# A change to a kernel

A Trainium2 kernel in raw Bass. Each change is traced through the code before it is run; then its result is given, and at the end why.

## The inputs

From the reference program:

~~~python
kernel_name = 'mk_macaron_d1_jaxref_r4_f051a0'
_drawn_inputs = setup_inputs
def setup_inputs(seed: int=0):
    np.random.seed(seed)
    _w = jnp.asarray
    def _L0_attn_setup():
        import jax, jax.numpy as jnp
        import numpy as np
        B, T, D = (2, 512, 512)
        QH, KVH = (16, 4)
        HD = D // QH
        def rotate_half(x):
            d = x.shape[-1] // 2
            return jnp.concatenate([-x[..., d:], x[..., :d]], axis=-1)
        def rope_tables(head_dim, seq_len, theta=10000.0):
            freqs = 1.0 / theta ** (jnp.arange(0, head_dim, 2, dtype=jnp.float32) / head_dim)
            t = jnp.arange(seq_len, dtype=jnp.float32)
            ang = t[:, None] * freqs[None, :]
            cos = jnp.tile(jnp.cos(ang), (1, 2))
            sin = jnp.tile(jnp.sin(ang), (1, 2))
            return (cos, sin)
        def apply_rope(x, cos, sin):
            c = cos[None, None, :, :]
            s = sin[None, None, :, :]
            return x * c + rotate_half(x) * s
        key = jax.random.key(seed)
        kx, kq, kk, kv, ko = jax.random.split(key, 5)
        scale = D ** (-0.5)
        return {'x': jax.random.normal(kx, (B, T, D), dtype=jnp.float32), 'wq': jax.random.normal(kq, (D, D), dtype=jnp.float32) * scale, 'wk': jax.random.normal(kk, (D, KVH * HD), dtype=jnp.float32) * scale, 'wv': jax.random.normal(kv, (D, KVH * HD), dtype=jnp.float32) * scale, 'wo': jax.random.normal(ko, (D, D), dtype=jnp.float32) * scale}
    _L0_attn_in = _L0_attn_setup()
    def _L0_ffn_setup():
        import jax, jax.numpy as jnp
        import numpy as np
        N_EXPERTS = 8
        TOP_K = 2
        D_MODEL = 512
        D_FF = 256
        BATCH, SEQ = (2, 512)
        def _trunc_normal(key, shape, fan_in):
            std = jnp.sqrt(1.0 / 3.0) / jnp.sqrt(float(fan_in))
            return jax.random.truncated_normal(key, -2.0, 2.0, shape, dtype=jnp.float32) * std
        key = jax.random.key(seed)
        kx, kr, k1, k2, k3 = jax.random.split(key, 5)
        x = jax.random.normal(kx, (BATCH, SEQ, D_MODEL), dtype=jnp.float32)
        router_w = jax.random.uniform(kr, (N_EXPERTS, D_MODEL), dtype=jnp.float32, minval=-1.0, maxval=1.0) / jnp.sqrt(float(D_MODEL))
        w1 = _trunc_normal(k1, (N_EXPERTS, D_MODEL, D_FF), D_MODEL)
        w2 = _trunc_normal(k2, (N_EXPERTS, D_MODEL, D_FF), D_MODEL)
        w3 = _trunc_normal(k3, (N_EXPERTS, D_FF, D_MODEL), D_FF)
        return {'x': x, 'router_w': router_w, 'w1': w1, 'w2': w2, 'w3': w3}
    _L0_ffn_in = _L0_ffn_setup()
    _d = {'L0_attn_x': _L0_attn_in['x'], 'L0_attn_wq': _L0_attn_in['wq'], 'L0_attn_wk': _L0_attn_in['wk'], 'L0_attn_wv': _L0_attn_in['wv'], 'L0_attn_wo': _L0_attn_in['wo'], 'L0_ffn_router_w': _L0_ffn_in['router_w'], 'L0_ffn_w1': _L0_ffn_in['w1'], 'L0_ffn_w2': _L0_ffn_in['w2'], 'L0_ffn_w3': _L0_ffn_in['w3']}
    _x0 = _d['L0_attn_x']
    _d['L0_attn_x'] = jax.random.normal(jax.random.fold_in(jax.random.key(seed), 1), (1, 2048, 512), dtype=_x0.dtype)
    del _x0
    return _d
def setup_inputs(seed=0):
    import zlib
    import numpy as np
    out = dict(_drawn_inputs(seed))
    spreads = {}
    factors = {}
    for name, (base, spread) in spreads.items():
        noise = np.random.default_rng([zlib.crc32(name.encode()), seed]).standard_normal(out[name].shape)
        drawn = base * np.exp(spread * noise) if base else spread * noise
        out[name] = jnp.asarray(drawn.astype(out[name].dtype))
    for name, factor in factors.items():
        out[name] = (out[name] * factor).astype(out[name].dtype)
    return out
~~~

## The kernel

This version passes the check below. Parts that the changes do not touch are left out, as marked.

~~~python
from contextlib import ExitStack
import concourse.bass as bass
from concourse import mybir
P = 128
T = 2048
D = 512
NT = T // P
NE = 8
FF = 256
NJ = 39
QH = 16
HD = 32
KVH = 4
NB = 4
BQ = 512
NG = 4
KT = 4 * NB
# ... lines 18 to 21 left out
U32 = mybir.dt.uint32
ALU = mybir.AluOpType
ACT = mybir.ActivationFunctionType
# ... lines 25 to 37 stand in the diff
CBW = 768
KB1 = 1024
BASE = 16640
Q0 = BASE
Q1 = Q0 + 32 * KB1
Q2 = Q0 + 64 * KB1
Q3 = Q0 + 96 * KB1
A_K = Q0 + 128 * KB1
A_V = A_K + 32 * KB1
A_T = A_V + 8 * KB1
E_SMALL = A_V + 2752
E_BIG = E_SMALL + 8000
KEEP = 222912
END = 229344
class Sems:
    def __init__(self, nc, ctx):
        self.nc, self.ctx, self.made = nc, ctx, {}
# ... lines 55 to 60 left out
        self.sem, self.n = sem, 0
    def up(self):
        self.n += 1
        return self.n
class Area:
    def __init__(self, nc, at, end):
        self.nc, self.at, self.end = nc, at, end
    def __call__(self, name, shape, dt=F32):
        n = 2 if dt == BF16 else 4
        for d in shape[1:]:
            n *= d
        t = self.nc.alloc_sbuf_tensor_at(name, shape, dt, offset=self.at)
        self.at += -(-n // 32) * 32
        assert self.at <= self.end, (name, self.at, self.end)
        return t
# ... lines 76 to 79 left out
    def set_banks(self, ids, at=0):
# ... lines 81 to 95 left out
    R.st = small(f"st{f}", [P, 4, 6])
# ... lines 97 to 101 left out
def weight_memory(nc, f, at_hi, at_up, at_down):
    W = Box()
# ... lines 104 to 107 left out
    W.K = nc.alloc_sbuf_tensor_at(f"KF{f}", [P, C_ZERO], F32, offset=A_V)
    return W
def route_memory(nc, f):
# ... lines 111 to 114 left out
    small = Area(nc, E_SMALL, E_BIG)
    r.IF = small(f"IF{f}", [P, 2, NT])
    r.OH = small(f"OH{f}", [P, 2, NT, NE])
    r.A = small(f"A{f}", [P, NT, NE], BF16)
    r.cm = small(f"cm{f}", [P, NE, 16])
    r.tl = small(f"tl{f}", [P, NE])
    r.c8 = small(f"c8{f}", [P, NE, NE])
    r.ba = small(f"ba{f}", [P, NE])
    r.en = small(f"en{f}", [P, NE])
    r.SL = small(f"SL{f}", [P, NT, NE])
    r.SF = small(f"SF{f}", [P, 2 * NT])
    r.SI = small(f"SI{f}", [P, 2 * NT], I32)
    r.HI = small(f"HI{f}", [P, 2, 2 * NT], I32)
    r.HF = small(f"HF{f}", [P, 2, 2 * NT])
    r.cj = small(f"cj{f}", [P, NJ, NE])
    r.EF = small(f"EF{f}", [P, NJ])
    r.EI = small(f"EI{f}", [P, NJ], I32)
    r.wd = small(f"wd{f}", [P, 4, NT])
# ... lines 133 to 138 stand in the diff
    return r
def expert_memory(nc, f):
    x = Box()
    t = Area(nc, E_BIG, KEEP)
    x.XG = t(f"XG{f}", [P, NG, D])
    x.XH = t(f"XH{f}", [P, D], F32R)
    x.XL = t(f"XL{f}", [P, D], F32R)
# ... lines 146 to 149 left out
    x.DH = t(f"DH{f}", [P, 2, D], F32R)
    x.DL = t(f"DL{f}", [P, 2, D], F32R)
    x.Y = t(f"Y{f}", [P, 3, D])
    return x
# ... lines 154 to 160 stand in the diff
    g.NM = keep("NM", [P, 16])
    g.M2 = keep("M2", [P, 4, 2, 4], F32R)
    g.mT = nc.alloc_sbuf_tensor_at("mT", [8, BQ], F32R, offset=keep.at)
    g.SM = keep("SM", [P, BQ])
    g.ones = keep("ones", [P, HD])
    g.ident = g.Kc[:, C_ID:C_ID + P]
    low = Area(nc, Q0, Q2)
    g.X = low("X0", [P, NT, D])
    g.R0 = router_memory(0, low, low, 2)
    g.W = [weight_memory(nc, 0, Q0, Q2, A_K), weight_memory(nc, 1, Q3, Q1, Q0)]
    g.r = [route_memory(nc, f) for f in range(2)]
    g.x = [expert_memory(nc, f) for f in range(2)]
    g.Qs = [nc.alloc_sbuf_tensor_at(f"Qs{b}", [P, QH, BQ], F32R, offset=Q0 + 32 * KB1 * b) for b in range(NB)]
    g.Ks = nc.alloc_sbuf_tensor_at("Ks", [P, KVH, T], F32R, offset=A_K)
    g.V = nc.alloc_sbuf_tensor_at("V", [P, NT, P], F32, offset=A_V)
    p = g.p = Box()
    t = Area(nc, A_T, KEEP)
    p.WQ = t("WQ", [P, 4, 768])
    p.X = t("XA", [P, 3, D])
    p.cs = t("cs", [P, 3, 64])
    p.xT = t("xTA", [P, D])
    p.t1 = t("t1", [P, 640])
    p.t2 = t("t2", [P, 640])
    p.N = t("NA", [P, 20, 96], F32R)
# ... lines 185 to 190 stand in the diff
    p.XH = late("XHA", [P, 2, D], F32R)
    p.XL = late("XLA", [P, 2, D], F32R)
    a = g.a = Box()
    t = Area(nc, A_T, KEEP)
    a.P4 = [t(f"P4{i}", [P, 4, BQ]) for i in range(2)]
    ot0 = t("OT0", [P, 4, BQ])
    a.WO = t("WO", [P, 4, D])
    a.R = t("R", [P, 4, 4])
    low = Area(nc, Q0, Q1)
    a.XO = low("XO", [P, 4, D])
    a.OTs = [ot0, low("OT1", [P, 4, BQ])]
    g.R1 = router_memory(1, low, t, 1)
    big = Area(nc, Q1, Q2)
    a.P4 += [big(f"P4{i}", [P, 4, BQ]) for i in range(2, 4)]
    a.CH = [big(f"CH{i}", [P, 4, BQ]) for i in range(2)]
def dve_stats(g, R, x4, c):
    ins = g.nc.vector.bn_stats(R.st[:, c, :], x4[:, c, :])
    ins.then_inc(g.dv.sem, 1)
    g.dv.up()
def dve_solve(g, R, c0, c1, k):
    s, dve, dv, sm = g.s, g.nc.vector, g.dv, R.sm
    dve.wait_ge(dv.sem, dv.n)
    for c in range(c0, c1):
        dve.bn_aggr(R.mv[:, c, :], R.st[:, c, :]).then_inc(dv.sem, 1)
        dv.up()
    var, sd, y, t = (sm[:, j, c0:c1] for j in range(4))
    dve.wait_ge(dv.sem, dv.n)
    dve.tensor_scalar(var, R.mv[:, c0:c1, 1], 1e-5, None, ALU.add).then_inc(s(f"var{R.f}"), 1)
    dve.wait_ge(s(f"sd{R.f}"), k + 1)
    dve_newton(g, var, sd, y, t)
def dve_newton(g, var, sd, y, t):
    dve, dv = g.nc.vector, g.dv
    dve.reciprocal(y, sd).then_inc(dv.sem, 1)
    dve.wait_ge(dv.sem, dv.up())
    dve.tensor_tensor(t, y, y, ALU.mult).then_inc(dv.sem, 1)
    dve.wait_ge(dv.sem, dv.up())
    dve.tensor_tensor(t, t, var, ALU.mult).then_inc(dv.sem, 1)
    dve.wait_ge(dv.sem, dv.up())
    dve.tensor_scalar(t, t, -0.5, 1.5, ALU.mult, ALU.add).then_inc(dv.sem, 1)
    dve.wait_ge(dv.sem, dv.up())
    dve.tensor_tensor(y, y, t, ALU.mult).then_inc(dv.sem, 1)
    dve.wait_ge(dv.sem, dv.up())
# ... lines 233 to 236 left out
def dve_room(g, R, q):
    s, dve, old = g.s, g.nc.vector, q - R.nx
    if old >= 0:
        dve.wait_ge(s(f"xst{R.f}_{old % R.nx}"), 16 * (old // R.nx + 1))
        bank, use = g.ring.where[("turn", R.f, 4 * old + 3)]
        dve.wait_ge(s(f"full{bank}"), use + 1)
def dve_scale(g, R, q, x4, c):
    o = 4 * q % (4 * R.nx)
    g.nc.vector.tensor_scalar(R.XN[:, o + c, :], x4[:, c, :], R.mv[:, c, 0:1], R.sm[:, 2, c:c + 1],
                              ALU.subtract, ALU.mult).then_inc(g.s(f"xn{R.f}"), 1)
def sp_store_xn(g, R, q):
    s, sp = g.s, g.nc.sync
    o = 4 * q % (4 * R.nx)
    sp.wait_ge(s(f"xn{R.f}"), 4 * q + 4)
    sp.dma_start(g.xnd[R.f][512 * q:512 * q + 512, :].rearrange("(i p) d -> p i d", p=P),
                 R.XN[:, o:o + 4, :]).then_inc(s(f"xst{R.f}_{q % R.nx}"), 16)
# ... lines 253 to 257 left out
def pe_turn(g, R, i):
    s, pe = g.s, g.nc.tensor
    pe.wait_ge(s(f"xn{R.f}"), i + 1)
    if i == 0:
        pe.wait_ge(s("const"), 32)
# ... lines 263 to 299 left out
def dve_best(g, R, q):
    s, dve, dv = g.s, g.nc.vector, g.dv
    bank, use = g.ring.where[("best", R.f, q)]
    dve.wait_ge(s(f"full{bank}"), use + 1)
    for c in range(4):
        dve.max(R.M8[:, 4 * q + c, :], bk(g, bank)[:, 32 * c:32 * c + NE]).then_inc(dv.sem, 1)
        dv.up()
    dve.wait_ge(dv.sem, dv.n)
# ... lines 308 to 316 left out
def sp_first(g):
    s, sp, d = g.s, g.nc.sync, g.d
    x = d["L0_attn_x"].rearrange("b t d -> (b t) d")
    for q in range(4):
        if q:
            sp.dma_start(g.X[:, 4 * q:4 * q + 4, :],
                         x[512 * q:512 * q + 512, :].rearrange("(i p) d -> p i d", p=P)).then_inc(s(f"x{q}"), 16)
        else:
# ... lines 325 to 331 stand in the diff
    sp.dma_start(g.W[0].K[:], d["consts"][:, 0:C_ZERO]).then_inc(s("kf0"), 16)
    for q in range(4):
        sp_store_xn(g, g.R0, q)
# ... lines 335 to 377 left out
def load_up(g, f, eng, lo, hi):
    for e in ORDER[f][lo:hi]:
        for h, w in enumerate((g.d["L0_ffn_w1"], g.d["L0_ffn_w2"])):
            eng.dma_start(
                g.W[f].WR[:, e * 2048:e * 2048 + 2048].rearrange("p (k h f) -> p k h f", k=4, h=2)[:, :, h, :],
                w[e].rearrange("(k p) f -> p k f", p=P)).then_inc(g.s(f"up{f}_{e}"), 16)
# ... lines 384 to 387 left out
def act_high(g, f, i):
    s, act, e = g.s, g.nc.scalar, ORDER[f][i]
    c = slice(e * 2048, e * 2048 + 2048)
    act.wait_ge(s(f"up{f}_{e}"), 32)
    act.copy(g.W[f].WH[:, c], g.W[f].WR[:, c]).then_inc(s(f"hi{f}"), 1)
# ... lines 393 to 396 left out
def pool_low(g, f, i):
    s, pool = g.s, g.nc.gpsimd
    pool.wait_ge(s(f"hi{f}"), i + 1)
    low_part(g, f, i, pool).then_inc(s(f"lop{f}"), 1)
def dve_low(g, f, i):
    s, dve = g.s, g.nc.vector
    dve.wait_ge(s(f"hi{f}"), i + 1)
    low_part(g, f, i, dve).then_inc(s(f"lov{f}"), 1)
def dve_route(g, f, R, low_in_between):
    s, dve = g.s, g.nc.vector
    K, r = g.W[f].K, g.r[f]
    M8, I8 = R.M8, R.I8
    rt = Count(s(f"route{f}"))
# ... lines 410 to 412 left out
    dve.tensor_tensor(r.wd[:, 0, :], M8[:, :, 1], M8[:, :, 0], ALU.subtract).then_inc(rt.sem, 1)
# ... lines 414 to 417 left out
    dve.tensor_tensor(r.OH[:], K[:, C_IOTA:C_IOTA + NE].unsqueeze(1).unsqueeze(1).to_broadcast([P, 2, NT, NE]),
                      r.IF[:].unsqueeze(3).to_broadcast([P, 2, NT, NE]), ALU.is_equal).then_inc(rt.sem, 1)
    dve.wait_ge(rt.sem, rt.up())
    dve.tensor_tensor(r.A[:], r.OH[:, 0, :, :], r.OH[:, 1, :, :], ALU.add).then_inc(rt.sem, 1)
    out["A"] = rt.up()
    dve.wait_ge(s(f"count{f}"), 1)
    dve.tensor_tensor(r.cm[:], bk(g, 1)[:, 0:NE].unsqueeze(2).to_broadcast([P, NE, 16]),
                      K[:, C_THR:C_THR + 16].unsqueeze(1).to_broadcast([P, NE, 16]), ALU.is_gt).then_inc(rt.sem, 1)
    dve.wait_ge(rt.sem, rt.up())
    dve.tensor_reduce(r.tl[:], r.cm[:], AX.X, ALU.add).then_inc(rt.sem, 1)
    dve.wait_ge(rt.sem, rt.up())
    dve.tensor_tensor(r.c8[:], K[:, C_TRI8:C_TRI8 + 64].rearrange("p (a b) -> p a b", b=NE),
                      r.tl[:].unsqueeze(1).to_broadcast([P, NE, NE]), ALU.mult).then_inc(rt.sem, 1)
    dve.wait_ge(rt.sem, rt.up())
    dve.tensor_reduce(r.ba[:], r.c8[:], AX.X, ALU.add).then_inc(rt.sem, 1)
    dve.wait_ge(rt.sem, rt.up())
    dve.wait_ge(s(f"rank{f}"), 1)
    dve.scalar_tensor_tensor(
        out=r.SL[:], in0=r.ba[:].unsqueeze(1).to_broadcast([P, NT, NE]), scalar=128.0,
        in1=bk(g, 0)[:, 0:P].rearrange("p (i e) -> p i e", e=NE), op0=ALU.mult, op1=ALU.add).then_inc(rt.sem, 1)
    dve.wait_ge(rt.sem, rt.up())
    for k in range(2):
        dve.tensor_tensor(r.OH[:, k], r.SL[:], r.OH[:, k], ALU.mult).then_inc(rt.sem, 1)
        rt.up()
    dve.wait_ge(rt.sem, rt.n)
    dve.tensor_reduce(r.SF[:].rearrange("p (k i) -> p k i", k=2), r.OH[:], AX.X, ALU.add).then_inc(rt.sem, 1)
# ... lines 444 to 447 left out
    dve.tensor_scalar(r.HI[:, 1, :], r.SI[:], 127, None, ALU.bitwise_and).then_inc(rt.sem, 1)
# ... lines 449 to 452 left out
    dve.tensor_scalar(r.wd[:, 2, :], r.wd[:, 1, :], 1.0, None, ALU.add).then_inc(rt.sem, 1)
# ... lines 454 to 456 left out
    dve.tensor_tensor(r.wd[:, 0, :], r.wd[:, 1, :], r.wd[:, 3, :], ALU.mult).then_inc(rt.sem, 1)
    dve.tensor_scalar(r.WV[:, 0, :], r.wd[:, 3, :], 0.5, None, ALU.mult)
    dve.wait_ge(rt.sem, rt.up())
# ... lines 460 to 472 stand in the diff
        for q in range(2 * h, 2 * h + 2):
            dve.tensor_tensor(r.LL[:, 8 * q:8 * q + 8, :], iot.unsqueeze(1).to_broadcast([P, 8, P]),
                              r.HF[:, 1, 8 * q:8 * q + 8].unsqueeze(2).to_broadcast([P, 8, P]),
# ... lines 476 to 478 left out
    dve.tensor_tensor(r.en[:], r.ba[:], r.tl[:], ALU.add).then_inc(rt.sem, 1)
    dve.wait_ge(rt.sem, rt.up())
    dve.tensor_tensor(r.cj[:], K[:, C_IOTAJ:C_IOTAJ + NJ * NE].rearrange("p (j e) -> p j e", e=NE),
                      r.en[:].unsqueeze(1).to_broadcast([P, NJ, NE]), ALU.is_ge).then_inc(rt.sem, 1)
    dve.wait_ge(rt.sem, rt.up())
    dve.tensor_reduce(r.EF[:], r.cj[:], AX.X, ALU.add).then_inc(rt.sem, 1)
# ... lines 485 to 488 left out
    out["EI"] = rt.up()
    dve.wait_ge(s(f"slots{f}"), 1)
# ... lines 491 to 500 stand in the diff
    return out
def act_route(g, f):
# ... lines 503 to 505 left out
def pe_route(g, f):
    s, pe, r, at = g.s, g.nc.tensor, g.r[f], g.routed[f]
    one = g.KB[:, CB_ONE:CB_ONE + P]
    pe.wait_ge(s(f"route{f}"), at["A"])
# ... lines 510 to 513 left out
    for i in range(NT - 1):
        ins = pe.matmul(bk(g, 0)[:, (i + 1) * NE:P].rearrange("p (i e) -> p i e", e=NE), one,
                        r.A[:, i:i + 1, :].to_broadcast([P, NT - 1 - i, NE]), start=False, stop=(i == NT - 2))
    ins.then_inc(s(f"rank{f}"), 1)
    for q in range(4):
        pe.wait_ge(s(f"route{f}"), at["LL", q])
        for n in range(8 * q, 8 * q + 8):
            ins = pe.matmul(bk(g, 2)[:, 0:3 * NJ], r.LL[:, n, :], r.HV[:, n, :, :].rearrange("p v j -> p (v j)"),
# ... lines 522 to 535 stand in the diff
        pool.indirect_dma_start(
            out=x.XG[:, j % NG, :], out_offset=None, in_=g.xnd[f][:, :],
            in_offset=bass.IndirectOffsetOnAxis(ap=r.TK[:, j:j + 1], axis=0)).then_inc(s(f"xg{f}_{j % NG}"), 16)
    pool.wait_ge(s(f"route{f}"), g.routed[f]["DI"])
    nx = (g.R0, g.R1)[f].nx
    for n in range(nx):
        pool.wait_ge(s(f"xst{f}_{n}"), 16 * (4 // nx))
    for j in range(NG - 1):
        gather(j)
    for j in range(NJ + 1):
        if j + NG - 1 < NJ:
# ... lines 547 to 559 stand in the diff
    low = (4, 4) if f == 0 else (7, 1)
    ev = [None] * NJ
    def transp(j):
        pe.wait_ge(s(f"xg{f}_{j % NG}"), 16 * (j // NG + 1))
        if j:
            pe.wait_ge(s("xl"), b + j)
        else:
            pe.wait_ge(s(f"route{f}"), g.routed[f]["DI"])
# ... lines 568 to 570 left out
    def up(j):
        if j == 0:
            pe.wait_ge(s(f"route{f}"), g.routed[f]["EI"])
            pe.wait_ge(s(f"hi{f}"), NE)
        ev[j] = pe.value_load(r.EI[0:1, j:j + 1], min_val=0, max_val=NE - 1)
        pe.wait_ge(s("xh"), b + j + 1)
        if j >= 2:
            pe.wait_ge(s("gg"), b + j - 1)
        for n, (part, w) in enumerate(((x.XH, W.WH), (x.XH, W.WL), (x.XL, W.WH))):
            if n == 1:
                if j == 0:
                    pe.wait_ge(s(f"lop{f}"), low[0])
                    pe.wait_ge(s(f"lov{f}"), low[1])
                pe.wait_ge(s("xl"), b + j + 1)
            for k in range(4):
                ins = pe.matmul(bk(g, 2 + j % 2), part[:, k * P:k * P + P],
                                w[:, bass.ds(ev[j] * 2048 + k * 512, 512)], start=(n == 0 and k == 0),
                                stop=(n == 2 and k == 3))
        ins.then_inc(s("h"), 1)
# ... lines 590 to 624 left out
def act_experts(g, f):
# ... lines 626 to 642 left out
    def split(j):
# ... lines 644 to 647 left out
        for k in range(2):
            act.copy(x.DH[:, k, :], W.W3[:, bass.ds(e * 1024 + k * 512, 512)]).then_inc(s("dh"), 1)
# ... lines 650 to 659 left out
def dve_experts(g, f):
# ... lines 661 to 663 left out
    def low(j):
        dve.wait_ge(s("xh"), b + j + 1)
        dve.tensor_tensor(x.XL[:], bk(g, 0), XHf, ALU.subtract).then_inc(s("xl"), 1)
    def gate(j):
# ... lines 668 to 670 left out
        dve.tensor_tensor(x.GG[:], x.G1[:], bk(g, 2 + j % 2)[:, FF:2 * FF], ALU.mult).then_inc(s("gg"), 1)
    def turned(j):
# ... lines 673 to 675 left out
        dve.tensor_tensor(x.GL[:], bk(g, 1)[:, 0:FF], GHf, ALU.subtract).then_inc(s("gl"), 1)
    def split(j):
        e = dve.value_load(r.EI[0:1, j:j + 1], min_val=0, max_val=NE - 1)
        for k in range(2):
            dve.wait_ge(s("dh"), bd + 2 * j + k + 1)
            ins = dve.tensor_tensor(x.DL[:, k, :], W.W3[:, bass.ds(e * 1024 + k * 512, 512)], DHf[:, k, :],
                                    ALU.subtract)
        ins.then_inc(s("dl"), 1)
    def weigh(j):
        dve.wait_ge(s("yp"), b + j + 1)
        if j >= 3:
            dve.wait_ge(*added(g, f, j - 3))
        dve.tensor_scalar(x.Y[:, j % 3, :], bk(g, 4 + j % 2), r.DW[:, j:j + 1], None, ALU.mult).then_inc(s("y"), 1)
    dve.wait_ge(s(f"route{f}"), g.routed[f]["DI"])
    low(0)
    for j in range(NJ + 1):
# ... lines 692 to 697 left out
        if j + 1 < NJ:
            low(j + 1)
        if j >= 1:
# ... lines 701 to 717 stand in the diff
    s, pe = g.s, g.nc.tensor
    _, G, h, c, k = key
    b = G // 4
    n = BQ if k < b else (c + 1) * P
    bank = pe_take(g, key)
    pe.matmul(bk(g, bank)[:, 0:n], g.Qs[b][0:96, G % 4 * 4 + h, c * P:c * P + P], g.Ks[0:96, G % 4, k * BQ:k * BQ + n],
              start=True, stop=True).then_inc(s(f"full{bank}"), 1)
def dve_top(g, key):
    s, dve = g.s, g.nc.vector
    _, G, h, c, k = key
    b = G // 4
    n = BQ if k < b else (c + 1) * P
# ... lines 730 to 732 left out
    if k < b:
        dve.tensor_reduce(dst, bk(g, bank)[:, 0:n], AX.X, ALU.max).then_inc(s(f"free{bank}"), 1)
    else:
        dve.tensor_tensor_reduce(
            out=bk(g, bank)[:, 0:n], in0=bk(g, bank)[:, 0:n], in1=g.KB[:, CB_MASK + BQ - n:CB_MASK + BQ], scale=1.0,
            scalar=-3.0e38, op0=ALU.add, op1=ALU.max, accum_out=dst).then_inc(s(f"free{bank}"), 1)
def dve_found(g, G):
    s, dve, dv = g.s, g.nc.vector, g.dv
# ... lines 741 to 743 left out
    dve.tensor_reduce(g.NM[:], g.PM[:, G % 2, :, 0:G // 4 + 1], AX.X, ALU.max, negate=True).then_inc(dv.sem, 1)
    dve.wait_ge(dv.sem, dv.up())
# ... lines 746 to 749 left out
    dve.tensor_copy(g.M2[:, :, 0, :], nm).then_inc(dv.sem, 1)
    dve.wait_ge(dv.sem, dv.up())
    dve.tensor_tensor(g.M2[:, :, 1, :], nm, M2f[:, :, 0, :], ALU.subtract).then_inc(s("m2"), 1)
# ... lines 753 to 766 left out
def act_shared(g, key):
    at = g.shared.index(key)
    if at == 0:
        return
    kind, G = g.shared[at - 1]
    if kind == "found":
        g.nc.scalar.wait_ge(g.s("md"), 16 * G + 16)
# ... lines 774 to 776 left out
def sp_found(g, G):
    s, sp, md = g.s, g.nc.sync, g.md[G]
    bank, use = g.ring.where[("found", G)]
    h = G % 4 * 4
    sp.wait_ge(s(f"free{bank}"), use + 1)
    sp.dma_start(md, g.mT[:].bitcast(F32)).then_inc(s("md"), 16)
    sp.wait_ge(s("md"), 16 * G + 16)
    sp.dma_start(g.Qs[G // 4][96:98, h:h + 4, :].bitcast(F32), md.rearrange("(a h) n -> a h n", a=2)).then_inc(s(f"top{G}"), 16)
def in_parts(i):
    return 1 <= i < 14
def project_plan(g):
    ring = g.ring
    ring.set_banks([5, 6, 7])
    ahead = [key for G in range(4) for key in tops_of(G)]
# ... lines 791 to 813 left out
    g.shared = [("found", G) for G in range(4)]
def turned_from_n(g, i):
    bank, use = g.ring.where[("stack", i, 4)]
# ... lines 817 to 863 stand in the diff
        dve.wait_ge(dv.sem, dv.up())
        dve.tensor_scalar(p.sm[:, 0:1], p.mv[:, b, 1:2], 1e-5, None, ALU.add).then_inc(s("pvar"), 1)
    def scale(i):
# ... lines 867 to 870 left out
        dve.tensor_scalar(p.X[:, b, :], p.X[:, b, :], p.mv[:, b, 0:1], y, ALU.subtract, ALU.mult).then_inc(s("pxn"), 1)
    def low(i):
# ... lines 873 to 875 left out
        dve.tensor_tensor(p.XL[:, i % 2, :], bk(g, 4), p.XH[:, i % 2, :].bitcast(F32), ALU.subtract).then_inc(s("pxl"), 1)
    def rope_split(i):
# ... lines 878 to 880 left out
        turn = lambda lo: p.cs[:, b, lo:lo + 16].unsqueeze(1).to_broadcast([P, 20, 16])
# ... lines 882 to 887 left out
        dve.tensor_tensor(hd(p.t2[:])[:, :, 16:32], qk[:, :, 0:16], turn(48), ALU.mult).then_inc(s("rope"), 1)
        dve.wait_ge(s("rope"), i + 1)
        dve.tensor_tensor(p.t1[:], p.t1[:], p.t2[:], ALU.add).then_inc(s("rsum"), 1)
# ... lines 891 to 899 left out
        dve.tensor_tensor(p.N[:, 0:16, 64:96], r[:, 0:16, :], Nf[:, 0:16, 0:32], ALU.subtract)
        dve.tensor_tensor(p.N[:, 16:20, 32:64], r[:, 16:20, :], Nf[:, 16:20, 0:32], ALU.subtract).then_inc(s("pN"), 1)
# ... lines 902 to 905 left out
    for i in range(NT + 1):
        for _, key in g.fill[i]:
            dve_top(g, key)
        for G in g.found[i]:
# ... lines 910 to 913 left out
            rope_split(i)
def act_project(g):
# ... lines 916 to 922 stand in the diff
    def turned(i):
        act.wait_ge(s("paT"), i + 1)
# ... lines 925 to 927 left out
    def stack(i):
        for q in range(5):
# ... lines 930 to 932 left out
            if q < 4:
                dst = g.Qs[i // 4][0:96, 4 * q:4 * q + 4, (i % 4) * P:(i % 4) * P + P]
            else:
                dst = g.Ks[0:96, :, i * P:i * P + P]
            act.copy(dst, src).then_inc(s(f"free{bank}"), 1)
    def doubled(i):
# ... lines 939 to 947 left out
        act.copy(p.N[:, 16:20, :].rearrange("p h (a d) -> p h a d", d=HD)[:, :, 0:3:2, :],
                 r[:, 16:20, :].unsqueeze(2).to_broadcast([P, 4, 2, HD])).then_inc(s("ndup"), 1)
# ... lines 950 to 964 left out
        for G in g.found[i]:
# ... lines 966 to 1033 left out
        for G in g.found[i]:
# ... lines 1035 to 1040 left out
ADDED = ((), (), (0, 1, 3, 4, 6), (0, 1, 3, 4, 6, 7, 9))
# ... lines 1042 to 1047 left out
def link_with(n):
    G, k = TILES[n]
    at = ADDED[G // 4].index(k)
# ... lines 1051 to 1058 left out
def attend_plan(g):
# ... lines 1060 to 1065 left out
    for n, (G, k) in enumerate(TILES):
        b = G // 4
        for j in range(4):
            at = 4 * n + j
# ... lines 1070 to 1109 left out
    plan += [("weigh", len(TILES) - 1), ("out", 15), ("xo", 3), ("xob", 3), ("up1", 4), ("tsum", 15), ("even", 15)]
# ... lines 1111 to 1119 left out
    for step in plan:
        if step[0] in ("top", "proj", "tsum", "even", "found"):
            ring.take(step)
        elif step[0] in ("turn", "logits", "best"):
            ring.take((step[0], 1, step[1]))
        if step[0] == "out":
            g.shared.append(("tsum", step[1]))
        elif step[0] == "foundcopy":
# ... lines 1128 to 1134 stand in the diff
def pe_attend(g):
    s, pe, a, ident = g.s, g.nc.tensor, g.a, g.ident
    all_projected(g, pe.wait_ge)
    def score(n, j):
        G, k = TILES[n]
        o, i = first(G // 4, k), 4 * n + j
        if k == 0 and j == 0:
            pe.wait_ge(s(f"top{G}"), 16)
        if i >= 3:
            pe.wait_ge(s("exp"), i - 2)
        pe.matmul(bk(g, i % 3)[:, o:BQ], g.Ks[0:98, G % 4, k * P:k * P + P], g.Qs[G // 4][0:98, G % 4 * 4 + j, o:BQ],
                  start=True, stop=True).then_inc(s("score"), 1)
    def weigh(n):
        G, k = TILES[n]
# ... lines 1149 to 1154 left out
        for h in range(4):
            ins = pe.matmul(bk(g, 3)[32 * h:32 * h + 32, o:BQ], g.V[:, k, q * HD:q * HD + HD],
                            a.P4[buffer_of(n)][:, h, o:BQ], start=(k == 0), stop=last)
        ins.then_inc(s("weigh"), 1)
        if last and ADDED[b]:
            pe.wait_ge(s("link"), LINKS[n - k + ADDED[b][-1]] + 1)
            for h in range(4):
                ins = pe.matmul(bk(g, 4)[32 * h:32 * h + 32, :], g.ones[:], a.CH[G % 2][:, h, :], start=False, stop=False)
# ... lines 1163 to 1186 left out
    def proj(key):
        _, b, c = key
# ... lines 1189 to 1205 left out
        kind = step[0]
# ... lines 1207 to 1226 left out
def act_attend(g):
# ... lines 1228 to 1230 left out
    def exp(n, j):
        G, k = TILES[n]
# ... lines 1233 to 1240 left out
        act.activation(a.P4[buffer_of(n)][:, j, o:BQ], bk(g, i % 3)[:, o:BQ], ACT.Exp, scale=scale).then_inc(s("exp"), 1)
# ... lines 1242 to 1252 left out
        kind = step[0]
# ... lines 1254 to 1267 left out
def pool_attend(g):
# ... lines 1269 to 1271 left out
        G, k = TILES[n]
# ... lines 1273 to 1276 left out
    def link(n):
        G, k = TILES[n]
        b = G // 4
        new = k == ADDED[b][1]
        to, one = a.CH[G % 2], a.P4[buffer_of(n)]
# ... lines 1282 to 1286 left out
        for h in range(4):
            pool.wait_ge(s("exp"), 4 * n + h + 1)
            ins = pool.tensor_tensor(to[:, h, :], two[:, h, :], one[:, h, :], ALU.add)
        ins.then_inc(s("link"), 1)
    for step in g.plan:
# ... lines 1292 to 1294 left out
                mask(n)
            if n in LINKS:
                link(n)
# ... lines 1298 to 1304 stand in the diff
def dve_attend(g):
    s, dve, a = g.s, g.nc.vector, g.a
    all_projected(g, dve.wait_ge)
    def add(key):
        _, b, c = key
# ... lines 1310 to 1313 left out
        dve.tensor_tensor(a.XO[:, c, :], bk(g, bank), a.XO[:, c, :], ALU.add).then_inc(s(f"free{bank}"), 1)
# ... lines 1315 to 1325 left out
    def even(key):
        G = key[1]
# ... lines 1328 to 1331 left out
        if G < 15:
            dve.tensor_tensor(o, o, bk(g, bank), ALU.mult).then_inc(s(f"free{bank}"), 1)
# ... lines 1334 to 1338 left out
    for step in g.plan:
        kind = step[0]
# ... lines 1341 to 1358 left out
        elif kind == "norm1":
# ... lines 1360 to 1365 left out
            dve_scale(g, g.R1, 3, a.XO, c)
        elif kind == "logits":
            dve_logits(g, g.R1, step[1])
        elif kind == "best":
            dve_best(g, g.R1, step[1])
def sp_attend(g):
    s, sp, d, a = g.s, g.nc.sync, g.d, g.a
    all_projected(g, sp.wait_ge)
    sp.dma_start(a.WO[:], d["L0_attn_wo"].rearrange("(k p) n -> p k n", p=P)).then_inc(s("wo"), 16)
    def rows(t, b):
        return t[BQ * b:BQ * b + BQ, :].rearrange("(i p) d -> p i d", p=P)
    for step in g.plan:
        kind, b = step[0], step[1] if len(step) > 1 else None
        if kind == "foundcopy":
            sp_found(g, b)
        elif kind == "xo":
            sp.wait_ge(s("score"), 64)
# ... lines 1383 to 1389 stand in the diff
            sp.dma_start(rows(g.out, b), a.XO[:]).then_inc(s("stored"), 16)
        elif kind == "scale" and step[2] == 3:
            sp_store_xn(g, g.R1, b)
        elif kind == "norm1" and b == 3:
            sp_store_xn(g, g.R1, 3)
        elif kind == "up1":
            if b:
                sp.wait_ge(s("weigh"), len(TILES))
                sp.wait_ge(s("sum"), len(SUMMED))
                sp.dma_start(g.W[1].K[:], d["consts"][:, 0:C_ZERO]).then_inc(s("kf1"), 16)
# ... lines 1400 to 1403 left out
    s, sp = g.s, g.nc.sync
# ... lines 1405 to 1408 left out
def build(nc, d, out):
    ctx = ExitStack()
    with ctx:
        g = Box()
        g.nc, g.d, g.out = nc, d, out
        g.s = s = Sems(nc, ctx)
# ... lines 1415 to 1423 stand in the diff
        first_plan(g)
        project_plan(g)
# ... lines 1426 to 1428 left out
        pe, act, dve, pool, sp = nc.tensor, nc.scalar, nc.vector, nc.gpsimd, nc.sync
# ... lines 1430 to 1444 left out
        for n in range(2):
            act.wait_ge(s(f"xst0_{n}"), 32)
# ... lines 1447 to 1461 stand in the diff
        sp_attend(g)
        pool_attend(g)
# ... lines 1464 to 1471 left out
        for e in range(4, NE):
            act_high(g, 1, e)
# ... lines 1474 to 1498 stand in the diff
    from concourse import mybir as mb
    kb = np.zeros((P, CBW), np.float32)
    kb[:, CB_U:CB_U + P] = np.triu(np.ones((P, P)), 1)
    kb[:, CB_ONE:CB_ONE + P] = 1.0
    kb[:, CB_MASK + 384:CB_MASK + 512] = np.triu(np.full((P, P), -1e30), 1)
    return kb.astype(mb.dt.np(mb.dt.bfloat16))
def rope_table():
    import numpy as np
    fr = np.float32(1.0) / np.float32(10000.0) ** (np.arange(0, HD, 2, dtype=np.float32) / np.float32(HD))
    ang = np.arange(T, dtype=np.float32)[:, None] * fr[None, :].astype(np.float32)
    c, s = np.cos(ang), np.sin(ang)
    return np.concatenate([c, c, -s, s], axis=1).astype(np.float32)
def router_rows(w):
    import numpy as np
    r = np.zeros((D, HD), np.float32)
    r[:, 0:NE] = np.asarray(w).T
    return r
def kernel(**inputs):
    import numpy as np
# ... lines 1518 to 1531 left out
~~~

## The check

Each version is built for the chip and then run in the instruction-level simulator with its race detector on. The run must end, and the outputs must be finite and agree with the reference within bounds. A version can fail by a data race, a semaphore race, a deadlock, NaN or inf, wrong values, a read of memory that it has not written, or a refusal by the build. The simulator fills memory that was never written with NaN and refuses most reads of bytes that still belong to an earlier tile.

## Change 1, to the kernel above

~~~diff
--- before.py
+++ after.py
@@ -25,13 +25,14 @@
 AX = mybir.AxisListType
 C_ID = 0
 C_PAD = 128
-C_IOTA = 130
+C_IOTA = C_PAD + 4
 C_TRI8 = C_IOTA + P
 C_THR = C_TRI8 + 64
 C_IOTAJ = C_THR + 16
 C_TOK = C_IOTAJ + NJ * NE
 C_ZERO = C_TOK + 2 * NT
-CW = C_ZERO + 512
+C_ONES = C_ZERO + 512
+CW = C_ONES + 512
 CB_U = 0
 CB_ONE = 128
 CB_MASK = 256
@@ -133,6 +134,7 @@
     r.WV = small(f"WV{f}", [P, 2, NT])
     r.TF = small(f"TF{f}", [P, NJ])
     r.TD = small(f"TD{f}", [P, NJ])
+    r.TI = small(f"TI{f}", [P, NJ], U32)
     r.TK = small(f"TK{f}", [P, NJ], U32)
     r.DI = small(f"DI{f}", [P, NJ], U32)
     r.DW = small(f"DW{f}", [P, NJ])
@@ -154,7 +156,7 @@
 def memory(nc, ctx, g):
     ctx.enter_context(nc.sbuf_tensor("fence", [P, (END - BASE) // 4 - 8], F32))
     keep = Area(nc, KEEP, END)
-    g.Kc = keep("K", [P, C_PAD + 2])
+    g.Kc = keep("K", [P, C_PAD + 4])
     g.KB = keep("KB", [P, CBW], BF16)
     g.RT = keep("RT", [P, 4 * HD])
     g.PM = keep("PM", [P, 2, 16, 4])
@@ -185,6 +187,7 @@
     p.st = t("stA", [P, 6])
     p.mv = t("mvA", [P, 3, 2])
     p.sm = t("smA", [P, 4])
+    p.ST = Area(nc, Q2, Q3)("ST", [P, 6, D])
     late = Area(nc, Q3, A_K)
     p.WH = late("WQH", [P, 4, 768], F32R)
     p.WL = late("WQL", [P, 4, 768], F32R)
@@ -325,7 +328,7 @@
             for i in range(4):
                 sp.dma_start(g.X[:, i, :], x[P * i:P * i + P, :]).then_inc(s(f"x0_{i}"), 16)
         if q == 1:
-            sp.dma_start(g.Kc[:], d["consts"][:, 0:C_PAD + 2]).then_inc(s("const"), 16)
+            sp.dma_start(g.Kc[:], d["consts"][:, 0:C_PAD + 4]).then_inc(s("const"), 16)
             sp.dma_start(g.KB[:], d["consts_b"]).then_inc(s("const"), 16)
             sp.dma_start(g.RT[:].rearrange("p (k e) -> p k e", e=HD),
                          d["router_t"].rearrange("(k p) e -> p k e", p=P)).then_inc(s("rt"), 16)
@@ -460,13 +463,16 @@
     dve.tensor_scalar(r.WV[:, 1, :], r.wd[:, 0, :], 0.5, None, ALU.mult).then_inc(rt.sem, 1)
     dve.wait_ge(rt.sem, rt.up())
     iot = K[:, C_IOTA:C_IOTA + P]
+    def tok(h):
+        at = C_TOK + (NT * h if f == 0 else 0)
+        return K[:, at:at + NT]
     for h in range(2):
         v = slice(NT * h, NT * h + NT)
         dve.tensor_tensor(r.HV[:, v, 2, :], iot[:, 0:NJ].unsqueeze(1).to_broadcast([P, NT, NJ]),
                           r.HF[:, 0, v].unsqueeze(2).to_broadcast([P, NT, NJ]), ALU.is_equal).then_inc(rt.sem, 1)
         dve.wait_ge(rt.sem, rt.up())
         dve.tensor_tensor(r.HV[:, v, 0, :], r.HV[:, v, 2, :],
-                          K[:, C_TOK:C_TOK + NT].unsqueeze(2).to_broadcast([P, NT, NJ]), ALU.mult)
+                          tok(h).unsqueeze(2).to_broadcast([P, NT, NJ]), ALU.mult)
         dve.tensor_tensor(r.HV[:, v, 1, :], r.HV[:, v, 2, :], r.WV[:, h, :].unsqueeze(2).to_broadcast([P, NT, NJ]),
                           ALU.mult).then_inc(rt.sem, 1)
         rt.up()
@@ -491,10 +497,16 @@
     ps = bk(g, 2)
     dve.tensor_copy(r.TF[:], ps[:, 0:NJ])
     dve.tensor_copy(r.DW[:], ps[:, NJ:2 * NJ])
-    dve.tensor_scalar(r.TD[:], ps[:, 2 * NJ:3 * NJ], g.Kc[:, C_PAD + 1:C_PAD + 2], g.Kc[:, C_PAD:C_PAD + 1],
+    pad = C_PAD + 2 * f
+    dve.tensor_scalar(r.TD[:], ps[:, 2 * NJ:3 * NJ], g.Kc[:, pad + 1:pad + 2], g.Kc[:, pad:pad + 1],
                       ALU.mult, ALU.add).then_inc(rt.sem, 1)
     dve.wait_ge(rt.sem, rt.up())
-    dve.tensor_copy(r.TK[:], r.TF[:]).then_inc(rt.sem, 1)
+    if f == 0:
+        dve.tensor_copy(r.TI[:], r.TF[:]).then_inc(rt.sem, 1)
+        dve.wait_ge(rt.sem, rt.up())
+        dve.tensor_scalar(r.TK[:], r.TI[:], T - 1, None, ALU.bitwise_and).then_inc(rt.sem, 1)
+    else:
+        dve.tensor_copy(r.TK[:], r.TF[:]).then_inc(rt.sem, 1)
     out["TK"] = rt.up()
     dve.tensor_tensor(r.DI[:], r.TD[:], r.TF[:], ALU.add).then_inc(rt.sem, 1)
     out["DI"] = rt.up()
@@ -522,14 +534,15 @@
                             start=(n == 0), stop=(n == 2 * NT - 1))
     ins.then_inc(s(f"slots{f}"), 1)
 def added(g, f, j):
-    n = len(g.acc[f])
-    return g.s(f"add{f}_{j % n}"), 16 * (j // n + 1)
-def all_added(g, f, wait):
-    for j in range(NJ - len(g.acc[f]), NJ):
-        wait(*added(g, f, j))
+    if f == 0:
+        return g.s(f"wrote_{j % 3}"), 16 * (j // 3 + 1)
+    return g.s("add1"), 16 * (j + 1)
+def all_written(g, wait):
+    for j in range(NJ - 3, NJ):
+        wait(*added(g, 0, j))
 def pool_experts(g, f, before_adding):
     s, pool, r, x = g.s, g.nc.gpsimd, g.r[f], g.x[f]
-    b, acc = f * NJ, g.acc[f]
+    b = f * NJ
     def gather(j):
         if j >= NG:
             pool.wait_ge(s("xgT"), b + j - NG + 1)
@@ -547,13 +560,18 @@
             gather(j + NG - 1)
         if j >= 1:
             pool.wait_ge(s("y"), b + j)
-            if j - 1 < len(acc):
-                before_adding(j - 1)
+            if f == 1 and j == 1:
+                before_adding()
+            elif f == 1:
+                pool.wait_ge(*added(g, 1, j - 2))
+            rows = bass.IndirectOffsetOnAxis(ap=r.DI[:, j - 1:j], axis=0)
+            y = x.Y[:, (j - 1) % 3, :]
+            if f == 0:
+                pool.indirect_dma_start(out=g.yd[:, :], out_offset=rows, in_=y, in_offset=None).then_inc(
+                    added(g, 0, j - 1)[0], 16)
             else:
-                pool.wait_ge(*added(g, f, j - 1 - len(acc)))
-            pool.indirect_dma_start(
-                out=acc[(j - 1) % len(acc)][:, :], out_offset=bass.IndirectOffsetOnAxis(ap=r.DI[:, j - 1:j], axis=0),
-                in_=x.Y[:, (j - 1) % 3, :], in_offset=None, compute_op=ALU.add).then_inc(added(g, f, j - 1)[0], 16)
+                pool.indirect_dma_start(out=g.out[:, :], out_offset=rows, in_=y, in_offset=None,
+                                        compute_op=ALU.add).then_inc(s("add1"), 16)
 def pe_experts(g, f):
     s, pe, r, x, W, ident = g.s, g.nc.tensor, g.r[f], g.x[f], g.W[f], g.ident
     b = f * NJ
@@ -701,17 +719,7 @@
             weigh(j - 1)
 def sp_start_sums(g):
     s, sp, d = g.s, g.nc.sync, g.d
-    x = d["L0_attn_x"].rearrange("b t d -> (b t) d")
-    zero = d["consts"][:, C_ZERO:CW]
-    sp.wait_ge(s("xg0_2"), 16)
-    for q in range(4):
-        sp.dma_start(g.x1[512 * q:512 * q + 512, :], x[512 * q:512 * q + 512, :]).then_inc(s("acc0"), 16)
-    sp.dma_start(g.x1[T:T + P, :], zero).then_inc(s("acc0"), 16)
-    for q in range(4):
-        sp.dma_start(g.x1b[512 * q:512 * q + 512, :].rearrange("(i p) d -> i p d", p=P),
-                     zero.unsqueeze(0).to_broadcast([4, P, D])).then_inc(s("acc1"), 16)
-    sp.dma_start(g.x1b[T:T + P, :], zero).then_inc(s("acc1"), 16)
-    sp.dma_start(g.out[T:T + P, :], zero).then_inc(s("dump"), 16)
+    sp.dma_start(g.out[T:T + P, :], d["consts"][:, C_ZERO:C_ZERO + D]).then_inc(s("dump"), 16)
 def tops_of(G):
     return [("top", G, h, c, k) for h in range(4) for c in range(4) for k in range(G // 4 + 1)]
 def pe_top(g, key):
@@ -817,47 +825,70 @@
     return g.s(f"full{bank}"), use + 1
 def sp_project(g):
     s, sp, d, p = g.s, g.nc.sync, g.d, g.p
-    all_added(g, 0, sp.wait_ge)
-    def load(i):
+    all_written(g, sp.wait_ge)
+    x = d["L0_attn_x"].rearrange("b t d -> (b t) d")
+    def rows(i):
         if i >= 3:
             sp.wait_ge(s("paT"), i - 2)
+        sp.dma_start(p.X[:, i % 3, :], x[i * P:i * P + P, :]).then_inc(s(f"xa{i % 3}"), 16)
+        if i < 3:
+            for h in range(2):
+                sp.dma_start(p.ST[:, 2 * i + h, :], g.yd[T * h + i * P:T * h + i * P + P, :]).then_inc(s(f"st{i}"), 16)
+    def turns(i):
+        if i >= 3:
             sp.wait_ge(s("rope"), i - 2)
-        sp.dma_start(p.X[:, i % 3, :], g.x1[i * P:i * P + P, :]).then_inc(s(f"xa{i % 3}"), 16)
         sp.dma_start(p.cs[:, i % 3, :], d["rope"][i * P:i * P + P, :]).then_inc(s(f"cs{i % 3}"), 16)
-    load(0)
+    rows(0)
     for name, o, n in (("wq", 0, 512), ("wk", 512, 128), ("wv", 640, 128)):
         sp.dma_start(p.WQ[:, :, o:o + n], d[f"L0_attn_{name}"].rearrange("(k p) n -> p k n", p=P)).then_inc(s("wqkv"), 16)
+    turns(0)
     for i in range(1, NT + 4):
         if i < NT:
-            load(i)
+            rows(i)
+            turns(i)
+        if i == 2:
+            sp.dma_start(g.Ks[96:98, :, :].bitcast(F32).rearrange("p h (a n) -> p (h a) n", n=512),
+                         d["consts"][0:2, C_ONES:C_ONES + 512].unsqueeze(1).to_broadcast([2, KT, 512])).then_inc(
+                             s("kone"), 16)
         for G in g.found.get(i - 3, ()):
             sp_found(g, G)
 def pool_project(g):
     s, pool, p = g.s, g.nc.gpsimd, g.p
-    all_added(g, 0, pool.wait_ge)
-    def second(i):
-        pool.wait_ge(s(f"xa{i % 3}"), 16 * (i // 3 + 1))
-        pool.dma_start(p.X[:, i % 3, :], g.x1b[i * P:i * P + P, :], accum_op=ALU.add).then_inc(s(f"xb{i % 3}"), 16)
-    for i in range(3):
-        second(i)
-    pool.memset(g.Ks[96:98, :, :].bitcast(F32), 1.0).then_inc(s("kone"), 1)
-    pool.wait_ge(s("kone"), 1)
-    pool.memset(g.ones[:], 1.0).then_inc(s("kone"), 1)
-    pool.wait_ge(s("kone"), 2)
+    all_written(g, pool.wait_ge)
+    def both(lo, hi, name):
+        pool.dma_start(g.yd[lo:hi, :], g.yd[T + lo:T + hi, :], accum_op=ALU.add).then_inc(s(name), 16)
+    both(3 * P, BQ, "both0")
+    for b in range(1, NB):
+        both(BQ * b, BQ * b + BQ, f"both{b}")
+    pool.memset(g.ones[:], 1.0).then_inc(s("ones"), 1)
     for j, (o, n) in enumerate(((0, 512), (512, 256))):
         pool.wait_ge(s("wqh"), j + 1)
         pool.tensor_tensor(p.WL[:, :, o:o + n], p.WQ[:, :, o:o + n], p.WH[:, :, o:o + n].bitcast(F32),
                            ALU.subtract).then_inc(s("wql"), 1)
     for i in range(3, NT):
-        second(i)
+        pool.wait_ge(s(f"xa{i % 3}"), 16 * (i // 3 + 1))
+        if i % 4 == 0 or i == 3:
+            pool.wait_ge(s(f"both{i // 4}"), 16)
+        pool.dma_start(p.X[:, i % 3, :], g.yd[i * P:i * P + P, :], accum_op=ALU.add).then_inc(s(f"xb{i % 3}"), 16)
+        if i == 5:
+            for j in range(3):
+                pool.wait_ge(s(f"st{j}"), 32)
+            both(0, 3 * P, "bothlast")
 def dve_project(g):
     s, dve, dv, p = g.s, g.nc.vector, g.dv, g.p
     Nf = p.N[:].bitcast(F32)
     hd = lambda ap: ap.rearrange("p (h d) -> p h d", d=HD)
-    all_added(g, 0, dve.wait_ge)
+    all_written(g, dve.wait_ge)
     def norm(i):
         b = i % 3
-        dve.wait_ge(s(f"xb{b}"), 16 * (i // 3 + 1))
+        if i < 3:
+            dve.wait_ge(s(f"xa{b}"), 16)
+            dve.wait_ge(s(f"st{i}"), 32)
+            for h in range(2):
+                dve.tensor_tensor(p.X[:, b, :], p.X[:, b, :], p.ST[:, 2 * i + h, :], ALU.add).then_inc(dv.sem, 1)
+                dve.wait_ge(dv.sem, dv.up())
+        else:
+            dve.wait_ge(s(f"xb{b}"), 16 * (i // 3))
         dve.bn_stats(p.st[:], p.X[:, b, :]).then_inc(dv.sem, 1)
         dve.wait_ge(dv.sem, dv.up())
         dve.bn_aggr(p.mv[:, b, :], p.st[:]).then_inc(dv.sem, 1)
@@ -916,7 +947,7 @@
     s, act, p = g.s, g.nc.scalar, g.p
     hd = lambda ap: ap.rearrange("p (h d) -> p h d", d=HD)
     act.activation(g.NM[:, 0:1], g.Kc[:, C_ID:C_ID + 1], ACT.Sqrt)
-    all_added(g, 0, act.wait_ge)
+    all_written(g, act.wait_ge)
     def root(i):
         act.wait_ge(s("pvar"), i + 1)
         act.activation(p.sm[:, 1:2], p.sm[:, 0:1], ACT.Sqrt).then_inc(s("psd"), 1)
@@ -1128,7 +1159,8 @@
             g.shared.append(("found", step[1]))
     g.plan = plan
 def all_projected(g, wait):
-    wait(g.s("kone"), 2)
+    wait(g.s("kone"), 16)
+    wait(g.s("ones"), 1)
     wait(g.s("pv"), NT)
     for bank in (5, 6, 7):
         wait(g.s(f"free{bank}"), g.projected[bank])
@@ -1298,7 +1330,9 @@
         elif step[0] == "xob":
             b = step[1]
             pool.wait_ge(s("xo"), 16 * b + 16)
-            pool.dma_start(a.XO[:], g.x1b[BQ * b:BQ * b + BQ, :].rearrange("(i p) d -> p i d", p=P),
+            if b == 0:
+                pool.wait_ge(s("bothlast"), 16)
+            pool.dma_start(a.XO[:], g.yd[BQ * b:BQ * b + BQ, :].rearrange("(i p) d -> p i d", p=P),
                            accum_op=ALU.add).then_inc(s("xob"), 16)
         elif step[0] == "split1":
             pool_low(g, 1, step[1])
@@ -1383,7 +1417,7 @@
             if b:
                 sp.wait_ge(s("xn1"), 4 * b)
                 sp.wait_ge(s("stored"), 16 * b)
-            sp.dma_start(a.XO[:], rows(g.x1, b)).then_inc(s("xo"), 16)
+            sp.dma_start(a.XO[:], rows(d["L0_attn_x"].rearrange("b t d -> (b t) d"), b)).then_inc(s("xo"), 16)
         elif kind == "store":
             bank, use = g.ring.where[("proj", b, 3)]
             sp.wait_ge(s(f"free{bank}"), use + 1)
@@ -1415,9 +1449,7 @@
         g.dv = Count(s("dve_chain"))
         g.bank = [ctx.enter_context(nc.psum_tensor(f"bank{i}", [P, 2, 512], F32)) for i in range(4)]
         g.xnd = [nc.dram_tensor(f"xn_{f}", [T, D], F32, kind="Internal").ap() for f in range(2)]
-        g.x1 = nc.dram_tensor("x1", [T + P, D], F32, kind="Internal").ap()
-        g.x1b = nc.dram_tensor("x1b", [T + P, D], F32, kind="Internal").ap()
-        g.acc = [(g.x1, g.x1b), (out,)]
+        g.yd = nc.dram_tensor("y", [2 * T + P, D], F32, kind="Internal").ap()
         g.md = [nc.dram_tensor(f"top_{G}", [8, BQ], F32, kind="Internal").ap() for G in range(4 * NB)]
         memory(nc, ctx, g)
         g.ring = Ring()
@@ -1447,15 +1479,13 @@
         for e in range(4, NE):
             act_high(g, 0, e)
         sp_start_sums(g)
-        def sum_started(j):
-            pool.wait_ge(s(f"acc{j}"), 80)
-        pool_experts(g, 0, sum_started)
+        pool_experts(g, 0, None)
         pe_experts(g, 0)
         act_experts(g, 0)
         dve_experts(g, 0)
         sp_project(g)
         pool_project(g)
-        all_added(g, 0, pe.wait_ge)
+        all_written(g, pe.wait_ge)
         pe_project(g)
         act_project(g)
         dve_project(g)
@@ -1474,25 +1504,27 @@
         for e in range(4, NE - 1):
             pool_low(g, 1, e)
         sp_down1(g)
-        def residual_stored(j):
+        def residual_stored():
             pool.wait_ge(s("stored"), 64)
             pool.wait_ge(s("dump"), 16)
         pool_experts(g, 1, residual_stored)
         pe_experts(g, 1)
         act_experts(g, 1)
         dve_experts(g, 1)
-        all_added(g, 1, sp.wait_ge)
+        sp.wait_ge(*added(g, 1, NJ - 1))
 def consts():
     import numpy as np
     k = np.zeros((P, CW), np.float32)
     k[:, C_ID:C_ID + P] = np.eye(P)
-    k[:, C_PAD] = T + np.arange(P)
-    k[:, C_PAD + 1] = -k[:, C_PAD]
+    for f in range(2):
+        k[:, C_PAD + 2 * f] = (2 - f) * T + np.arange(P)
+        k[:, C_PAD + 2 * f + 1] = -k[:, C_PAD + 2 * f]
+    k[:, C_ONES:C_ONES + 512] = 1.0
     k[:, C_IOTA:C_IOTA + P] = np.arange(P)
     k[:, C_TRI8:C_TRI8 + 64] = (np.arange(NE)[None, :] < np.arange(NE)[:, None]).reshape(1, 64)
     k[:, C_THR:C_THR + 16] = 128 * np.arange(16)
     k[:, C_IOTAJ:C_IOTAJ + NJ * NE] = np.repeat(np.arange(NJ), NE)
-    k[:, C_TOK:C_TOK + 2 * NT] = np.arange(P)[:, None] + P * (np.arange(2 * NT) % NT)[None, :]
+    k[:, C_TOK:C_TOK + 2 * NT] = np.arange(P)[:, None] + P * np.arange(2 * NT)[None, :]
     return k
 def consts_b():
     import numpy as np
~~~

### Trace

1. The hunks, in order.
- Constants: `C_IOTA` 130→132, new `C_ONES`, larger `CW`.
- Memory: new `r.TI`, `g.Kc` 132 wide, new `p.ST` at Q2.
- `sp_first`: wider Kc load.
- `dve_route`: `tok(h)`, pad columns by `f`, `TK` through `TI`.
- `added`/`all_written`: semaphores `wrote_0..2` and `add1`.
- `pool_experts`: f=0 makes plain scatters into `g.yd`; f=1 adds into `g.out`.
- `sp_start_sums`: only the dump rows of `out` remain.
- Projection: `st0..2`, `both0..3`, `bothlast`, `kone` by DMA, `ones`.
- Attention: XO comes from the input plus `yd`.
- Build: `x1`/`x1b` become `y`, with 2T+P rows; the constants are refilled.

2. Does the space hold? `C_TRI8`=260, `C_THR`=324, `C_IOTAJ`=340, `C_TOK`=652, `C_ZERO`=684. `W.K` takes 684·4 = 2736 bytes, and `E_SMALL` starts 2752 after A_V: 16 bytes spare.
The small area through `en` ends at 2272 (128+1024+256+512+32+256+32+32). SL through HF bring it to 3552, cj to 4800, EF and EI to 5120, wd and WV to 5504. Six 160-byte tiles make 6464, under 8000.
In the keep area Kc rounds to 544 bytes, and 520 also rounded to 544. ST is 6·512·4 = 12288 bytes inside Q2..Q3. All fit.

3. Are the f=0 indices right? `k[:, C_TOK:...]` now holds p+128·i for i up to 31, and `tok(1)` starts 16 columns later, so choice 1 yields token+2048.
An occupied slot has `TD` = pad−pad = 0, hence DI = h·2048+token. An empty slot has TF=0 and DI = 4096+p, below the 4224 rows of `g.yd`.
`TK` is TI & 2047, which recovers the token. The operation is an integer AND between SBUF tiles, like the printed `ALU.bitwise_and` on `SI`; `dve.wait_ge(rt.sem, rt.up())` separates it from the copy. For f=1, columns 130/131 give 2048+p.
The dtypes of `LL` and `HV` are left out, so whether they hold 4095 exactly cannot be read here.

4. Do the `wrote_` counts meet? j=0,3,...,36 gives 13 increments on `wrote_0`, or 208. `wrote_1` ends at j=37 and `wrote_2` at j=38, also 208 each. `all_written` asks for 208 on each.
`weigh(j)` waits `added(g, f, j - 3)` before `y` number j+1, so one semaphore never carries two scatters in flight. No count is ambiguous.

5. What orders consecutive f=0 scatters? At loop j the pool executes `pool.wait_ge(s("y"), b + j)` and then scatters tile j−1; the old wait on an earlier add survives only under `elif f == 1`.
Tile 36's scatter therefore follows tile 33's completion, through `weigh(36)`. Tiles 34 and 35 may still be in flight. Likewise 37 waits for 34 and 38 for 35. The removed code alternated two tensors and waited for the previous add on the same one.
The Trainium skill, on DMA engines, states that two DMAs on one engine or queue are not ordered and that only the completion semaphore orders them. Issue from the pool queue therefore closes nothing.

6. Can two such scatters name the same bytes? Occupied rows cannot, since each (h, token) pair has one slot.
Empty slots write row 4096+p, where p depends only on the partition. Two empty slots on the same partition in different tiles share a row.
There are 4096 assignments. NJ=39 is the most tiles that eight partial tails can need; a typical split needs near 36, since eight tails average half a tile. Tiles such as 36, 37 and 38 are then wholly empty, and each writes all of rows 4096..4223.
Nothing on the path from one scatter to the next carries completion: `y` comes from the Vector engine, whose newest wait is three tiles back. Unless the split needs 38 or 39 tiles, two whole-tile writes to the same DRAM rows are unordered.
DW is 0 for those slots, so both write zeros, and no printed line reads those rows: the values are harmless, the accesses still unordered.

7. Is the new read side ordered? SP reads rows i·128 and 2048+i·128 for i<3 after `all_written`. `both(3 * P, BQ, ...)` starts at row 384, and later blocks at 512, 1024 and 1536, so they are disjoint from those reads.
`both(0, 3 * P, "bothlast")` runs after `st0..2` reach 32. The XO add for b=0 waits `bothlast`; for b=1..3 the pool passed `both1..3` at i=4, 8, 12. Closed by `pool.wait_ge(s(f"both{i // 4}"), 16)`.

8. Projection slots. `norm(i)` for i=0..2 waits `xa` 16 and `st` 32, then two adds, each followed by a `dv.sem` wait. For i=3 `xb0` needs 16; for i=15 it needs 80, with increments at 3, 6, 9, 12, 15.
`rows(i)` overwrites slot i%3 after `paT` ≥ i−2, when tile i−3 has been transposed. `cs` keeps its `rope` wait in `turns`. WQ loads precede `turns(0)`, which waits on nothing, so no cycle forms.
ST lies where `Qs[2]` goes later. That write belongs to i=8 and descends from norm 2, so its reads are finished.

9. `kone`: the destination viewed as [2,16,512] covers 4·2048 elements per partition, and the source broadcasts 512 ones. The bytes last held W0's down weights, whose final use precedes the last `y`, hence `all_written`. Readers of partitions 96:98 pass `all_projected`, with `kone` 16 and `ones` 1.

10. f=1: `add1` is a chain; j=1 calls `residual_stored`, and j≥2 waits 16·(j−1). The final wait is 624 = 16·39. The dump-row load is fenced by `dump` 16.
`sp_start_sums` lost its `xg0_2` wait. It now only reads constants and writes `out[T:]`, so nothing needed that wait.

11. Weighing: indices, counts, space and read-side ordering hold. One fault stands: f=0 scatters up to two tiles back are unordered with the current one, and empty slots share rows 4096..4223. Numbers would survive it. A detector that follows DRAM writes through indirect offsets should report it during the first expert phase, ahead of anything later. Some doubt remains over how indirect rows are tracked. The forecast is a data race on `g.yd`.

Verdict before the run: it fails with a data race (chance of passing: 45 in 100).

### Result

The version was refused by the build.

~~~text
AssertionError: dma_start(accum_op=add): each DMA descriptor would accumulate 4096 source elements, over the DGE compute engine's limit of 2048 (NEURON_ISA_TPB_DMA_MAX_CCE_ELEMENT); on TRN2 such a descriptor aborts, hangs or returns wrong sums. Pass max_dma_last_dim=8192 (bytes) or smaller to split the rows.
  line 1561, in kernel: build(nc, aps, out)
  line 1487, in build: pool_project(g)
  line 860, in pool_project: both(3 * P, BQ, "both0")
  line 859, in both: pool.dma_start(g.yd[lo:hi, :], g.yd[T + lo:T + hi, :], accum_op=ALU.add).then_inc(s(name), 16)
~~~

## Why change 1 failed

Another version passed the same check. Against the failing version (the hunks that bear on the fault; 8 others are left out):

~~~diff
--- before.py
+++ after.py
@@ -497,9 +497,12 @@
     ps = bk(g, 2)
     dve.tensor_copy(r.TF[:], ps[:, 0:NJ])
     dve.tensor_copy(r.DW[:], ps[:, NJ:2 * NJ])
-    pad = C_PAD + 2 * f
-    dve.tensor_scalar(r.TD[:], ps[:, 2 * NJ:3 * NJ], g.Kc[:, pad + 1:pad + 2], g.Kc[:, pad:pad + 1],
-                      ALU.mult, ALU.add).then_inc(rt.sem, 1)
+    if f == 0:
+        dve.scalar_tensor_tensor(out=r.TD[:], in0=ps[:, 2 * NJ:3 * NJ], scalar=1.0, in1=K[:, C_SPARE:C_SPARE + NJ],
+                                 op0=ALU.subtract, op1=ALU.mult).then_inc(rt.sem, 1)
+    else:
+        dve.tensor_scalar(r.TD[:], ps[:, 2 * NJ:3 * NJ], g.Kc[:, C_PAD + 1:C_PAD + 2], g.Kc[:, C_PAD:C_PAD + 1],
+                          ALU.mult, ALU.add).then_inc(rt.sem, 1)
     dve.wait_ge(rt.sem, rt.up())
     if f == 0:
         dve.tensor_copy(r.TI[:], r.TF[:]).then_inc(rt.sem, 1)
@@ -846,17 +852,14 @@
         if i < NT:
             rows(i)
             turns(i)
-        if i == 2:
-            sp.dma_start(g.Ks[96:98, :, :].bitcast(F32).rearrange("p h (a n) -> p (h a) n", n=512),
-                         d["consts"][0:2, C_ONES:C_ONES + 512].unsqueeze(1).to_broadcast([2, KT, 512])).then_inc(
-                             s("kone"), 16)
         for G in g.found.get(i - 3, ()):
             sp_found(g, G)
 def pool_project(g):
     s, pool, p = g.s, g.nc.gpsimd, g.p
     all_written(g, pool.wait_ge)
     def both(lo, hi, name):
-        pool.dma_start(g.yd[lo:hi, :], g.yd[T + lo:T + hi, :], accum_op=ALU.add).then_inc(s(name), 16)
+        pool.dma_start(g.yd[lo:hi, :], g.yd[T + lo:T + hi, :], accum_op=ALU.add,
+                       max_dma_last_dim=8192).then_inc(s(name), 16)
     both(3 * P, BQ, "both0")
     for b in range(1, NB):
         both(BQ * b, BQ * b + BQ, f"both{b}")
@@ -1449,7 +1454,7 @@
         g.dv = Count(s("dve_chain"))
         g.bank = [ctx.enter_context(nc.psum_tensor(f"bank{i}", [P, 2, 512], F32)) for i in range(4)]
         g.xnd = [nc.dram_tensor(f"xn_{f}", [T, D], F32, kind="Internal").ap() for f in range(2)]
-        g.yd = nc.dram_tensor("y", [2 * T + P, D], F32, kind="Internal").ap()
+        g.yd = nc.dram_tensor("y", [2 * T + 3 * P, D], F32, kind="Internal").ap()
         g.md = [nc.dram_tensor(f"top_{G}", [8, BQ], F32, kind="Internal").ap() for G in range(4 * NB)]
         memory(nc, ctx, g)
         g.ring = Ring()
@@ -1516,10 +1521,9 @@
     import numpy as np
     k = np.zeros((P, CW), np.float32)
     k[:, C_ID:C_ID + P] = np.eye(P)
-    for f in range(2):
-        k[:, C_PAD + 2 * f] = (2 - f) * T + np.arange(P)
-        k[:, C_PAD + 2 * f + 1] = -k[:, C_PAD + 2 * f]
-    k[:, C_ONES:C_ONES + 512] = 1.0
+    k[:, C_PAD] = T + np.arange(P)
+    k[:, C_PAD + 1] = -k[:, C_PAD]
+    k[:, C_SPARE:C_SPARE + NJ] = -(2 * T + np.arange(P)[:, None] + P * (np.arange(NJ) % 3)[None, :])
     k[:, C_IOTA:C_IOTA + P] = np.arange(P)
     k[:, C_TRI8:C_TRI8 + 64] = (np.arange(NE)[None, :] < np.arange(NE)[:, None]).reshape(1, 64)
     k[:, C_THR:C_THR + 16] = 128 * np.arange(16)
~~~

The build stops at the first DRAM-to-DRAM accumulate, `both(3 * P, BQ, "both0")`. It adds `g.yd[T + lo:T + hi, :]` into `g.yd[lo:hi, :]`. Rows 384 to 511 are 128 rows of 512 fp32, and both sides are whole consecutive rows of one tensor, so each is one contiguous run of 65536 elements. The Trainium skill's DMA page says that software can split a contiguous single-dim pattern into an outer dim that is a multiple of 16. 65536 / 16 gives the 4096 elements per descriptor that the message prints, so the row boundary of 512 was likely merged away and the run cut into 16.

The limit of 2048 comes from the message. The same skill page agrees with it: the maximum element count for CCE is 2048 on trn2. Every later call is larger: by the same split, a 512-row block would give 16384 and `bothlast` 12288 (not run).

The accumulates into `p.X` and `a.XO` move runs of 512 per SBUF partition, and the message does not name them.

The repair adds `max_dma_last_dim=8192` inside `both`. That is 8192 / 4 = 2048 elements, exactly the limit, and it covers all five calls. It cures the fault: the same sums are made by smaller descriptors.

On a chip. The build refuses this version, so no program exists and nothing reaches a chip.

The trace in hindsight. Step 7 missed the fault, though its ordering claims hold. It took up `both(3 * P, BQ, ...)` and checked only rows and semaphores, assuming that an accumulating DMA from DRAM to DRAM is as legal as the removed `second(i)`, whose destination was SBUF. No step asked how many contiguous elements one descriptor would hold. 128·512 / 16 = 4096 against the CCE limit of 2048 would have pointed to it before the run. Step 11's "One fault stands" and its forecast of a data race were therefore false: the build refused the accumulate before any detector ran.

Steps 5 and 6 name a second fault, the empty slots sharing rows 4096 to 4223. It was not run, because the build ended first. The ordering argument stands in the printed code, and the passing version does not have the overlap: `C_SPARE` spreads empty slots over `P * (np.arange(NJ) % 3)`, with `2 * T + 3 * P` rows. Tiles that share a row then lie a multiple of three apart, and the wait on `added(g, f, j - 3)` orders them.

Step 6's exception for 38 tiles holds only for whole-tile writes: an empty tail of tile 37 can share rows with the empty tile 38.

To carry over. When a change adds an accumulating DMA whose two sides are both contiguous DRAM, work out the elements per descriptor after rows merge and the run is split, and compare that with the CCE limit of 2048 on trn2 before checking its ordering.
